# A change to a kernel

A Trainium2 kernel in raw Bass. Each change is traced through the code before it is run; then its result is given, and at the end why.

## The inputs

From the reference program:

~~~python
kernel_name = 'mk_early_fusion_d2_tok_img256_r4_02622d'
~~~

The reference program's inputs, by name, type and shape:

~~~text
x: float32 [8, 3, 64, 64]
txt: float32 [8, 77, 64]
L0_tok_ln1_g: float32 [192]
L0_tok_ln1_b: float32 [192]
L0_tok_W1: float32 [192, 64]
L0_tok_b1: float32 [64]
L0_tok_ln2_g: float32 [64]
L0_tok_ln2_b: float32 [64]
L0_tok_Wp1: float32 [64, 64]
L0_tok_bp1: float32 [64]
L0_tok_lnp_g: float32 [64]
L0_tok_lnp_b: float32 [64]
L0_tok_Wp2: float32 [64, 64]
L0_tok_bp2: float32 [64]
L0_attn_ln_g: float32 [64]
L0_attn_ln_b: float32 [64]
L0_attn_w_qkv: float32 [64, 768]
L0_attn_w_out: float32 [256, 64]
L0_attn_b_out: float32 [64]
L0_attn_res_kernel: float32 [8, 1, 33, 1]
L0_ffn_Wr: float32 [64, 8]
L0_ffn_br: float32 [8]
L0_ffn_ln_g: float32 [8, 64]
L0_ffn_ln_b: float32 [8, 64]
L0_ffn_W1: float32 [8, 64, 256]
L0_ffn_b1: float32 [8, 256]
L0_ffn_W2: float32 [8, 256, 64]
L0_ffn_b2: float32 [8, 64]
L1_attn_e: float32 [4, 512, 64]
L1_attn_p: float32 [512, 64]
L1_attn_ln_scale: float32 [64]
L1_attn_W_q: float32 [8, 64, 64]
L1_attn_W_k: float32 [8, 64, 64]
L1_attn_W_v: float32 [8, 64, 64]
L1_attn_W_o: float32 [64, 512]
L1_attn_gamma: float32 [1, 8, 1, 1]
L1_ffn_sW1: float32 [64, 64]
L1_ffn_sb1: float32 [64]
L1_ffn_sW2: float32 [64, 128]
L1_ffn_sb2: float32 [128]
L1_ffn_sW3: float32 [128, 64]
L1_ffn_sb3: float32 [64]
L1_ffn_eW1: float32 [4, 64, 128]
L1_ffn_eb1: float32 [4, 128]
L1_ffn_eW2: float32 [4, 128, 64]
L1_ffn_eb2: float32 [4, 64]
L1_ffn_eW3: float32 [4, 64, 64]
L1_ffn_eb3: float32 [4, 64]
L1_ffn_gW: float32 [64, 4]
L1_ffn_gb: float32 [4]
~~~

## The kernel

This version passes the check below. Parts that the changes do not touch are left out, as marked.

~~~python
import itertools
from contextlib import ExitStack
import numpy as np
import concourse.bass as bass
from concourse import mybir
F32 = mybir.dt.float32
F32R = mybir.dt.float32r
ALU = mybir.AluOpType
ACT = mybir.ActivationFunctionType
AX = mybir.AxisListType
B = 8
D = 64
# ... lines 13 to 23 left out
BP = B // 2
# ... lines 25 to 34 left out
NP = 270
TT = 90
NT = 3
# ... lines 38 to 43 left out
E1 = 4
# ... lines 45 to 93 left out
X_B1, X_SB2, X_EB1, X_EB2, X_GAM, X_GAR, X_BR, X_GB, X_S3, X_E2, X_E3, X_WO, X_F2, X_B2, X_SB3, X_EB3 = (
    0, 16, 17, 21, 23, 31, 33, 41, 45, 109, 365, 621, 749, 1773, 1777, 1778)
X_RB, X_GW = 1780, 1780 + 2 * E0
X_W = X_GW + 2 * E1
def program(nc, xpatch, txt, w1, ln1, vec, mat, wide, const, taps, out):
    with ExitStack() as ctx:
# ... lines 100 to 102 left out
        def sem(name):
            if name not in sems:
                sems[name] = nc.alloc_semaphore(name=name)
            return sems[name]
# ... lines 107 to 110 left out
        PS = ctx.enter_context(nc.psum_tensor("PS", [128, 8, 512], F32))
        CO = sb("CO", [128, C_W])
        VE = sb("VE", [128, V_W])
# ... lines 114 to 117 left out
        WI = sb("WI", [128, X_W])
# ... lines 119 to 143 left out
        def spin(n, bank=7, low=0):
# ... lines 145 to 152 left out
        def warm(function, n=0):
            nc.scalar.activation(WU[:, n:n + 1], CO[0:1, 0:1], function)
        S = ExitStack()
# ... lines 156 to 172 left out
        TA = -(-2 * U // 3)
# ... lines 174 to 183 left out
        with nc.Block() as block:
            @block.sync
            def _(sp):
# ... lines 187 to 194 left out
                sp.dma_start(WI[:, :], wide).then_inc(sem("wides"), 16)
# ... lines 196 to 208 left out
            def _(act):
# ... lines 210 to 214 left out
                def centred(k, dst, src, rows):
# ... lines 216 to 218 left out
                    nc.scalar.activation(dst[:, :], src, ACT.Identity, bias=MN[0:rows, k:k + 1]).then_inc(sem("w_cent"), 1)
# ... lines 220 to 234 left out
                nc.scalar.activation(TR[:, :], PS[:, 1, 0:HC], ACT.Sqrt, bias=col(CO, C_EPS)).then_inc(sem("p_std"), 1)
# ... lines 236 to 239 left out
                nc.scalar.activation(TQ[:, :], TC[:, :], ACT.Square, bias=CB[:, 0:1]).then_inc(sem("t2_sq"), 1)
                nc.scalar.activation(TB[:, :], TC[:, :], ACT.Identity, bias=CB[:, 0:1]).then_inc(sem("t2_b"), 1)
                act.wait_ge(sem("t2_var"), 1)
                nc.scalar.activation(TR[:, :], PS[:, 4, 0:HC], ACT.Sqrt, bias=col(CO, C_EPS)).then_inc(sem("t2_std"), 1)
# ... lines 244 to 249 left out
                nc.scalar.activation(TQ[:, :], PS[:, 5, 0:HC], ACT.Square, bias=CB[:, 1:2]).then_inc(sem("tp_sq"), 1)
                nc.scalar.activation(TB[:, :], PS[:, 5, 0:HC], ACT.Identity, bias=CB[:, 1:2]).then_inc(sem("tp_b"), 1)
                act.wait_ge(sem("tp_var"), 1)
                nc.scalar.activation(TR[:, :], PS[:, 6, 0:HC], ACT.Sqrt, bias=col(CO, C_EPS)).then_inc(sem("tp_std"), 1)
# ... lines 254 to 262 left out
                for n, t in ((1, True), (0, False)):
                    nc.scalar.activation(AI[:, n, :, :], PS[0:TA, 4, 0:12].rearrange("p (c k) -> p c k", c=2), ACT.Sqrt,
                                         scale=1.0 + EPS if t else 1.0,
                                         bias=col(CO, C_EPS2 if t else C_EPS, TA)).then_inc(sem("a_std"), 1)
# ... lines 267 to 274 left out
                for c in range(2):
# ... lines 276 to 281 left out
                    nc.scalar.activation(XAP[:, s, one + 1:one + 90], PL[:, s, 1:90], ACT.Identity, scale=V3[:, 0:1],
                                         bias=VE[:, V_BA:V_BA + 1])
                    nc.scalar.activation(XAP[:, s, one:one + 1], PL[:, s, 0:1], ACT.Identity, scale=V3[:, 0:1],
                                         bias=V3[:, 1:2])
# ... lines 286 to 300 left out
            def _(pe):
# ... lines 302 to 365 left out
                def spread(n, c, bank):
                    for g, cols in enumerate(spans):
                        last = nc.tensor.matmul(PS[:, bank, cols], AW[:, n, c, 2 * g:2 * g + 2, :].rearrange("p a d -> p (a d)"),
                                                ident[0:TA, 0:TA], start=True, stop=True)
                    last.then_inc(sem("a_spread"), 1)
                pe.wait_ge(sem("a_wide_first"), 1)
                spread(1, 0, 5)
                pe.wait_ge(sem("a_wide_second"), 1)
                spread(1, 1, 6)
                pe.wait_ge(sem("a_kept"), 2)
                pe.wait_ge(sem("a_wide_first"), 2)
                spread(0, 0, 1)
                pe.wait_ge(sem("a_wide_second"), 2)
                spread(0, 1, 2)
                spin(10)
            @block.vector
            def _(dve):
# ... lines 383 to 392 left out
                v.reciprocal(TR[:, :], TR[:, :]).then_inc(sem("p_rstd"), 1)
# ... lines 394 to 397 left out
                v.reciprocal(TR[:, :], TR[:, :]).then_inc(sem("t2_rstd"), 1)
# ... lines 399 to 402 left out
                v.reciprocal(TR[:, :], TR[:, :]).then_inc(sem("tp_rstd"), 1)
# ... lines 404 to 412 left out
                for n in (1, 0):
                    dve.wait_ge(sem("a_std"), 2 - n)
                    v.reciprocal(AI[:, n, :, :], AI[:, n, :, :]).then_inc(sem("a_inv"), 1)
# ... lines 416 to 419 left out
                for c in range(2):
                    dve.wait_ge(sem("a_spread"), c + 1)
                    v.tensor_tensor(A2[:, c, :], AC[:, c, :], PS[:, 5 + c, 0:2 * U], ALU.mult).then_inc(sem("a_norm"), 1)
                    s = slice(2 * c, 2 * c + 2)
# ... lines 424 to 438 left out
        KT = 2 * NT
        KS = BP * KT
        flat = AA[:, :, :, :].rearrange("p b h n -> p (b h n)")
        sizes = {"XM": BP * NP, "LSQ": BP * NP, "LCE": BP * NP, "LSW": KS * D, "WR": KS * E0, "RL": KS * E0, "RD": KS * E0,
                 "RT": KS * E0, "R1": KS * E0, "R2": KS * E0, "RE": KS * E0, "RM": 3 * KS, "LV": KS, "LST": 2 * KS}
        places = dict(zip(sizes, itertools.accumulate(sizes.values())))
        assert places["LST"] <= (B - 1) * H * SW
# ... lines 446 to 448 left out
        XM, LSQ, LCE = (within(n, 128, NP) for n in ("XM", "LSQ", "LCE"))
        LSW = within("LSW", TT, D)
        WR = flat[0:TT, places["WR"] - sizes["WR"]:places["WR"]]
        RL, RD, RT, R1, R2, RE = (within(n, TT, E0) for n in ("RL", "RD", "RT", "R1", "R2", "RE"))
        RM, LST = (within(n, TT, KS) for n in ("RM", "LST"))
        LV = flat[0:TT, places["LV"] - sizes["LV"]:places["LV"]]
        VARS, LOGITS = 6, 7
        def need(eng, *waits):
            for name, value in waits:
                if value > 0:
                    eng.wait_ge(sem(name), value)
        def tiles(g):
            return slice(g * TT, (g + 1) * TT)
        def centre(p, bank):
            return nc.tensor.matmul(PS[:, bank, 0:NP], CO[:, C_CEN:C_CEN + 128], HT[:, p, :], start=True, stop=True)
        def variances(p, bank, c):
            for g in range(NT):
# ... lines 466 to 474 stand in the diff
            for g in range(NT):
                k = p * KT + 2 * g
                last = nc.tensor.matmul(PS[:, bank, tiles(g)], LSW[:, k:k + 2, :].rearrange("p a d -> p (a d)"),
                                        ident[0:TT, 0:TT], start=True, stop=True)
            return last
        def squares(p, bank):
            return nc.scalar.activation(LSQ[:, p, :], PS[:, bank, 0:NP], ACT.Square)
        def roots(dst, src, twice):
            return nc.scalar.activation(dst, src, ACT.Sqrt, scale=1.0 + EPS if twice else 1.0,
                                        bias=col(CO, C_EPS2 if twice else C_EPS, TT))
        def widened(p, n):
            k = slice(p * KT, (p + 1) * KT)
            return nc.scalar.copy(LSW[:, k, :], LST[:, n, k].unsqueeze(2).broadcast_to([TT, KT, D]))
        def normalised(p, bank):
            return nc.vector.tensor_tensor(XM[:, p, :], LCE[:, p, :], PS[:, bank, 0:NP], ALU.mult)
        def turned(p, n, bank):
            for g in range(NT):
                c = (p * NT + g) * 2 * n
                last = nc.tensor.transpose(PS[0:2 * n, bank, tiles(g)], WR[:, c:c + 2 * n], ident[0:TT, 0:TT])
            return last
        def high_weights(p, n, bank):
            return nc.scalar.copy(WT[0:2 * n, p, :], PS[0:2 * n, bank, 0:NP])
        def low_weights(p, n, bank):
# ... lines 498 to 504 stand in the diff
            nc.vector.tensor_tensor(L, L, bias.unsqueeze(1).broadcast_to([TT, KS, n]), ALU.add
                                    ).then_inc(sem(tag + "_read"), 1)
            dve.wait_ge(sem(tag + "_read"), 2)
            nc.vector.tensor_reduce(RM[:, 0, :], L, AX.X, ALU.max).then_inc(sem(tag + "_read"), 1)
            dve.wait_ge(sem(tag + "_read"), 3)
            nc.vector.tensor_tensor(RD[:, :, 0:n], L, RM[:, 0, :].unsqueeze(2).broadcast_to([TT, KS, n]), ALU.subtract
                                    ).then_inc(sem(tag + "_sub"), 1)
        def router_dve(dve, tag, n, gates):
            v = nc.vector
            K = KS
# ... lines 515 to 519 left out
            wide = lambda x: x.unsqueeze(2).broadcast_to([TT, K, n])
            iota = CO[0:TT, C_IOTA:C_IOTA + n].unsqueeze(1).broadcast_to([TT, K, n])
            L, D_, T, O1, O2 = (x[:, :, 0:n] for x in (RL, RD, RT, R1, R2))
            top = RM[:, 0, :]
            for k, hot in enumerate((O1, O2)):
                step(v.tensor_tensor(T, L, wide(top), ALU.is_lt))
# ... lines 526 to 528 left out
                if k == 0:
                    step(v.scalar_tensor_tensor(out=L, in0=hot, scalar=-1e30, in1=L, op0=ALU.mult, op1=ALU.add))
                    step(v.tensor_reduce(RM[:, 2, :], L, AX.X, ALU.max))
# ... lines 532 to 534 left out
            if gates:
                step(v.tensor_reduce(RM[:, 1, :], RE[:, :, 0:n], AX.X, ALU.add))
                step(v.reciprocal(RM[:, 2, :], RM[:, 1, :]))
# ... lines 538 to 542 left out
            step(v.reciprocal(RM[:, 2, :], RM[:, 1, :]))
            v.tensor_tensor(WR[:, 0:K * n].rearrange("p (k n) -> p k n", n=n), T, wide(RM[:, 2, :]), ALU.mult
                            ).then_inc(sem(tag + "_w"), 1)
        def ranked(dve, tag, pairs, bank, part):
            v = nc.vector
            k = slice(pairs[0] * KT, (pairs[-1] + 1) * KT)
            n = len(pairs) * KT
# ... lines 550 to 556 left out
            wide = lambda x: x.unsqueeze(2).broadcast_to([TT, n, E0])
            iota = CO[0:TT, C_IOTA:C_IOTA + E0].unsqueeze(1).broadcast_to([TT, n, E0])
            L, T, O1, O2, apart = (x[:, k, :] for x in (RL, RT, R1, R2, RD))
            top, index, second = (RM[:, x, k] for x in range(3))
            def highest(hot, top):
                step(v.tensor_tensor(T, L, wide(top), ALU.is_lt))
# ... lines 563 to 565 left out
            if part == 0:
                step(v.tensor_tensor(L, PS[0:TT, bank, pairs[0] * KT * E0:(pairs[-1] + 1) * KT * E0].rearrange(
                    "p (k n) -> p k n", n=E0), wide(LST[:, 0, k]), ALU.mult))
                step(v.tensor_tensor(L, L, WI[0:TT, X_BR:X_BR + E0].unsqueeze(1).broadcast_to([TT, n, E0]), ALU.add))
                step(v.tensor_reduce(top, L, AX.X, ALU.max))
                highest(O1, top)
            else:
                step(v.scalar_tensor_tensor(out=L, in0=O1, scalar=-1e30, in1=L, op0=ALU.mult, op1=ALU.add))
                step(v.tensor_reduce(second, L, AX.X, ALU.max))
                highest(O2, second)
                step(v.tensor_tensor(apart, O1, O2, ALU.subtract))
                step(v.tensor_tensor(O1, O1, O2, ALU.add))
# ... lines 578 to 620 stand in the diff
        VU = ts("VU", [128, 3, 2, H * DH])
        M3 = ts("M3", [NL, 2, 4])
        E3 = ts("E3", [NL, H, U])
        Z3 = ts("Z3", [NL, 4, H])
        P3 = ts("P3", [128, 2, H, NL])
        M1 = ts("M1", [UT, 4, 4])
# ... lines 627 to 639 left out
        MX = ts("MX", [NL, 4, 4])
        ZZ = ts("ZZ", [NL, 2, 3, 2 * H])
# ... lines 642 to 656 left out
        SMALL = slice(NL, SW)
# ... lines 658 to 667 left out
        with nc.Block() as block:
            @block.tensor
            def _(pe):
                def project(b):
                    if b > 1:
                        pe.wait_ge(sem("f_pt"), upto(b - 1, 2, 2))
                    elif b:
# ... lines 675 to 689 left out
                def scores3(b):
# ... lines 691 to 697 left out
                    for hh in range(2):
                        for r in range(4):
                            rows = slice(32 * r, 32 * r + 32)
# ... lines 701 to 703 left out
                def scores1(b):
# ... lines 705 to 709 left out
                    for hh in range(2):
                        for t in range(2):
                            for r in range(4):
                                rows = slice(32 * r, 32 * r + 32)
# ... lines 714 to 833 left out
                def centred():
                    pe.wait_ge(sem("f_pt"), upto(B - 1, 2, 2))
                    pe.wait_ge(sem("f_res"), upto(2 * len(EARLY) - 1, 3, 3))
                    for p in EARLY:
                        centre(p, p).then_inc(sem("d_centred"), 1)
                def spreads():
                    for p in EARLY:
                        pe.wait_ge(sem("d_squared"), p + 1)
                        variances(p, NORMS, KT * p).then_inc(sem("d_var"), 1)
                def router():
                    pe.wait_ge(sem("d_rooted"), 2)
                    for p in EARLY:
                        pe.wait_ge(sem("d_kept"), p + 1)
                        logits(p, WI[:, X_RB:X_RB + 2 * E0], E0, NORMS).then_inc(sem("d_logit"), 1)
                def scales():
                    for p in EARLY:
                        pe.wait_ge(sem("d_widened"), p + 1)
                        spread(p, p).then_inc(sem("d_spread"), 1)
# ... lines 852 to 977 left out
                centre(BP - 1, 0).then_inc(sem("d_centred"), 1)
                pe.wait_ge(sem("d_squared"), BP)
                variances(BP - 1, 1, KT * (BP - 1)).then_inc(sem("d_var"), 1)
                spin(6, NORMS)
            @block.scalar
            def _(act):
# ... lines 984 to 987 left out
                def exps3(b, first=0, end=H):
                    act.wait_ge(sem("f_m3"), upto(b, 1, 1))
                    for h in range(first, end):
                        r, hh = h % 4, h // 4
                        last = nc.scalar.activation(E3[:, h, :], PS[0:NL, bank(b, r), hh * U:(hh + 1) * U], ACT.Exp,
                                                    bias=M3[:, hh, r:r + 1], accum_out=Z3[:, 1, h:h + 1])
                    if end == H:
                        last.then_inc(sem("f_e3"), 1)
                def exps1(b, k):
# ... lines 997 to 1001 left out
                    for r in (2 * k, 2 * k + 1):
                        for hh in range(2):
                            for t in range(2):
                                h, c = 4 * hh + r, (2 * hh + t) * NL
                                last = nc.scalar.activation(E1_[:, h, t, :], PS[0:UT, r, c:c + NL], ACT.Exp,
                                                            bias=M1[:, r, 2 * hh + t:2 * hh + t + 1],
# ... lines 1008 to 1089 left out
                def squared():
                    for p in EARLY:
                        act.wait_ge(sem("d_centred"), p + 1)
                        squares(p, p).then_inc(sem("d_squared"), 1)
                    warm(ACT.Sqrt)
                def rooted(pairs, bank):
                    k = slice(pairs[0] * KT, (pairs[-1] + 1) * KT)
                    act.wait_ge(sem("d_var"), pairs[-1] + 1)
                    for n, twice in enumerate((False, True)):
                        roots(LST[:, n, k], PS[0:TT, bank, k], twice).then_inc(sem("d_rooted"), 1)
                def widths():
                    act.wait_ge(sem("d_inv"), 1)
                    for p in EARLY:
                        widened(p, 1).then_inc(sem("d_widened"), 1)
# ... lines 1104 to 1125 left out
                def halved(p):
# ... lines 1127 to 1129 left out
                    for r in range(2):
                        for g in range(4):
                            h = 4 * g + r
                            last = nc.scalar.activation(EE[:, p % 2, h, :], PS[0:NL, SCORES + r, g * KP:g * KP + NL], ACT.Exp,
                                                        bias=MX[:, r, g:g + 1], accum_out=ZZ[:, p % 2, 0, h:h + 1])
# ... lines 1135 to 1169 left out
                squares(BP - 1, 0).then_inc(sem("d_squared"), 1)
                rooted(LATE, 1)
            @block.gpsimd
            def _(pool):
# ... lines 1174 to 1193 left out
                def normalised(i):
                    p, own = i // 2, slice(i % 2 * H, (i % 2 + 1) * H)
                    pool.wait_ge(sem("n_zr"), p + 1)
                    pool.wait_ge(sem("n_e0"), p + 1)
                    nc.gpsimd.tensor_tensor(AA[0:NL, i, :, 0:NL], EE[:, p % 2, own, :],
                                            ZR[:, p % 2, own].unsqueeze(2).broadcast_to([NL, H, NL]),
                                            ALU.mult).then_inc(sem("n_a"), 1)
# ... lines 1201 to 1218 left out
            def _(dve):
# ... lines 1220 to 1250 left out
                def inverse3(b):
                    dve.wait_ge(sem("f_z3"), upto(b, 4, 3))
                    v.reciprocal(Z3[:, 0, :], Z3[:, 3, :]).then_inc(sem("f_z3"), 1)
# ... lines 1254 to 1261 left out
                def inverse1(b):
                    e1 = E1_[:, :, :, :].rearrange("p h t n -> p (h t) n")
                    dve.wait_ge(sem("f_z1"), upto(b, 2, 1))
                    v.reciprocal(Z1[:, 2, :], Z1[:, 1, :]).then_inc(sem("f_z1"), 1)
# ... lines 1266 to 1289 left out
                def kept(p, bank):
                    dve.wait_ge(sem("d_squared"), p + 1)
                    v.tensor_copy(LCE[:, p, :], PS[:, bank, 0:NP]).then_inc(sem("d_kept"), 1)
# ... lines 1293 to 1295 left out
                def inverted():
                    k = slice(0, len(EARLY) * KT)
                    dve.wait_ge(sem("d_rooted"), 2)
                    v.reciprocal(LST[:, :, k], LST[:, :, k]).then_inc(sem("d_inv"), 1)
# ... lines 1300 to 1303 left out
                def rescaled():
                    for p in EARLY:
                        dve.wait_ge(sem("d_spread"), p + 1)
                        normalised(p, p).then_inc(sem("d_done"), 1)
# ... lines 1308 to 1360 left out
                def summed(i):
# ... lines 1362 to 1371 left out
                    v.reciprocal(z[:, 2, :], z[:, 1, :]).then_inc(sem("n_z"), 1)
# ... lines 1373 to 1405 left out
                v.reciprocal(RC[:, :], CT[:, :]).then_inc(sem("n_rc"), 1)
# ... lines 1407 to 1422 left out
        S = ExitStack()
# ... lines 1424 to 1452 left out
        ACC, MADE = (0, 7), 5
# ... lines 1454 to 1464 left out
        with nc.Block() as block:
            @block.tensor
            def _(pe):
# ... lines 1468 to 1478 left out
                def weights(s, t):
# ... lines 1480 to 1530 left out
                def query(n, s):
                    if s == 0:
                        need(pe, ("d_x", n + 1), ("d_vr", n), ("d_ls", n))
                    elif n:
# ... lines 1535 to 1554 left out
                def by_token(n, k):
                    need(pe, ("d_ks", n + 1) if k else ("d_pr", 2 * n + 2))
                    for r, c in diagonal:
                        g = (2 * r + c) * D
                        last = nc.tensor.matmul(PS[HALVES[c], MADE + r, :], XZ[HALVES[r], n, g:g + D],
                                                W2[HALVES[r], k, :, :].rearrange("p h d -> p (h d)"), start=True, stop=True)
                    last.then_inc(sem("d_v" if k else "d_k"), 1)
                def rest(n):
                    need(pe, ("d_vm", n + 1))
                    for j in range(2):
                        for c in range(2):
                            last = nc.tensor.matmul(PS[HALVES[c], MADE, 0:4 * D].rearrange("p (k t d) -> p k t d", k=2, t=2),
# ... lines 1567 to 1603 left out
                def piece(n, name):
                    if name == "keys":
                        by_token(n, 0)
                    elif name == "values":
                        by_token(n, 1)
                    elif name == "rest":
                        rest(n)
                    elif name[:5] == "query":
# ... lines 1612 to 1614 left out
                def body(b):
                    for m in range(UNITS):
                        if m < LAST:
                            scores(b, m + 1)
                        elif b + 1 < B:
                            scores(b + 1, 0)
                        for what, name in PIECES[m]:
                            if what:
# ... lines 1623 to 1628 stand in the diff
                    if s == 1:
                        pe.wait_ge(sem("e_widened"), 1)
                        spread(BP - 1, 5).then_inc(sem("e_spread"), 1)
                    for p in range(BP - 1):
                        if after(s, p) == 0:
                            need(pe, ("m_s", 3 * (p + 1)), ("m_wb", t))
                            halves(GATE, YA[:, p % 2, :, :], True, True).then_inc(sem("f_half"), 1)
                        if after(s, p) == 1:
                            need(pe, ("f_sum", p + 1), ("m_wb", t))
                            centre(p, GATE).then_inc(sem("f_centred"), 1)
                        if after(s, p) == 2:
                            need(pe, ("f_squared", p + 1), ("m_wb", t))
                            variances(p, GATE + 1, 0).then_inc(sem("f_var"), 1)
# ... lines 1642 to 1649 left out
                    if s >= LAG:
# ... lines 1651 to 1657 left out
                        weights(s, t)
# ... lines 1659 to 1669 left out
                for p in range(2):
                    need(pe, ("f_widened", p + 1), ("m_g", 2 * E0 * BP))
                    spread(p, 2 + p).then_inc(sem("f_spread"), 1)
                own_sum(PAIRS - 1)
                need(pe, ("f_sum", BP))
                centre(BP - 1, 1).then_inc(sem("f_centred"), 1)
                query(0, 0)
                need(pe, ("f_squared", BP), ("m_wb", STEPS))
                variances(BP - 1, GATE + 1, 0).then_inc(sem("f_var"), 1)
# ... lines 1679 to 1681 left out
                for p in (2, 3):
                    need(pe, ("f_widened", p + 1), ("f_done", p - 1))
                    spread(p, 6 - p).then_inc(sem("f_spread"), 1)
# ... lines 1685 to 1690 left out
                spin(4, MADE)
            @block.scalar
            def _(act):
                def gelu(p, j):
# ... lines 1695 to 1697 left out
                    nc.scalar.activation(GE[:, ring(p, j), :, :], PS[:, HIDDEN + 2 * (j % 2):HIDDEN + 2 * (j % 2) + 2, 0:NP],
                                         ACT.Gelu, bias=FB1[:, j:j + 1]).then_inc(sem("m_g"), 1)
                def rooted(pairs):
                    need(act, ("f_lv", pairs[-1] + 1))
                    k = slice(pairs[0] * KT, (pairs[-1] + 1) * KT)
                    roots(LST[:, 0, k], LV[:, k], True).then_inc(sem("f_rooted"), 1)
                def widths(pairs, n):
                    need(act, ("f_inv", n))
                    for p in pairs:
                        widened(p, 0).then_inc(sem("f_widened"), 1)
# ... lines 1708 to 1713 left out
                def keys(n):
                    need(act, ("d_k", n + 1), ("d_k2", n))
                    nc.scalar.activation(KQ[:, :].rearrange("p (t n) -> p t n", t=2), PS[:, MADE:MADE + 2, :], ACT.Square
                                         ).then_inc(sem("d_ks"), 1)
                def values(n):
                    need(act, ("d_v", n + 1), ("d_pv", UNITS * (n - 1)))
                    nc.scalar.copy(VM[:, n % 2, :, :], PS[:, MADE:MADE + 2, :]).then_inc(sem("d_vm"), 1)
                def rest(n):
                    need(act, ("d_l", n + 1), ("d_lk", n), ("d_pv", UNITS * (n - 1)))
                    nc.scalar.activation(LS[:, :], PS[:, MADE, 0:2 * D], ACT.Square).then_inc(sem("d_ls"), 1)
                    nc.scalar.copy(VR[:, n % 2, :, :], PS[:, MADE, 2 * D:4 * D].rearrange("p (t d) -> p t d", t=2)
# ... lines 1725 to 1737 left out
                def body(b):
                    for m in range(UNITS):
                        if b + 1 < B:
                            if m < 2:
                                squared(b + 1, m)
                            if m == 2:
                                keys(b + 1)
# ... lines 1745 to 1757 stand in the diff
                        if after(s, p) == 1:
                            need(act, ("f_centred", p + 1))
                            squares(p, GATE).then_inc(sem("f_squared"), 1)
                    for k in range(4):
                        gelu(s // PAIRS, 4 * (s % PAIRS) + k)
                        if s == 0 and k == 1:
                            need(act, ("e_inv", 1))
                            widened(BP - 1, 1).then_inc(sem("e_widened"), 1)
# ... lines 1766 to 1773 left out
                squares(2, GATE).then_inc(sem("f_squared"), 1)
                rescaled((0, 1), 1)
                need(act, ("f_centred", 4))
                squares(3, 1).then_inc(sem("f_squared"), 1)
# ... lines 1778 to 1780 left out
                widths((2, 3), 2)
                warm(ACT.Exp)
                keys(0)
                values(0)
                exps(0, 0)
# ... lines 1786 to 1791 stand in the diff
            @block.vector
            def _(dve):
                v = nc.vector
                def summed(p, bank):
                    need(dve, ("f_half", p + 1))
                    v.tensor_tensor(HT[:, p, :], PS[:, bank, 0:NP], HT[:, p, :], ALU.add).then_inc(sem("f_sum"), 1)
                def centred(p, bank):
                    need(dve, ("f_squared", p + 1))
                    v.tensor_copy(LCE[:, p, :], PS[:, bank, 0:NP]).then_inc(sem("f_kept"), 1)
                def varied(p):
                    need(dve, ("f_var", p + 1))
                    v.tensor_copy(LV[:, p * KT:(p + 1) * KT], PS[0:TT, GATE + 1, 0:KT]).then_inc(sem("f_lv"), 1)
                def inverted(n, pairs):
                    need(dve, ("f_rooted", n))
                    k = slice(pairs[0] * KT, (pairs[-1] + 1) * KT)
                    v.reciprocal(LST[:, 0, k], LST[:, 0, k]).then_inc(sem("f_inv"), 1)
                def rescaled(p, bank):
                    need(dve, ("f_spread", p + 1), ("f_kept", p + 1))
                    normalised(p, bank).then_inc(sem("f_done"), 1)
# ... lines 1811 to 1813 left out
                def weighted(t):
                    p, q = divmod(t, PAIRS)
                    need(dve, ("m_y", t + 1), ("m_wb", t + 1), ("m_s", 3 * (p - 1) + 1 + q // 2 if p else 0))
                    v.scalar_tensor_tensor(out=YW[:, q, :, :], in0=PS[:, OUT:OUT + 2, 0:NP], scalar=WI[:, X_B2 + q:X_B2 + q + 1],
# ... lines 1818 to 1821 left out
                def norms(n):
# ... lines 1823 to 1846 left out
                def gathered(b):
                    need(dve, ("d_pv", UNITS * (b + 1)), ("d_res", b))
# ... lines 1849 to 1851 left out
                def body(b):
                    for m in range(UNITS):
                        if m < LAST:
                            clamp(b, m + 1)
                        if b + 1 < B:
                            if m < 2:
                                paired(b + 1, m)
                            if m == 2:
                                norms(b + 1)
# ... lines 1861 to 1866 stand in the diff
                need(dve, ("e_inv", 1), ("e_logit", 1))
                ranked(dve, "e", LATE, LOGITS, 0)
                ranked(dve, "e", LATE, LOGITS, 1)
                need(dve, ("e_spread", 1))
                normalised(BP - 1, 5).then_inc(sem("e_done"), 1)
                need(dve, ("r_tanh", 1))
                v.scalar_tensor_tensor(out=RT, in0=RD, scalar=0.5, in1=RM[:, 1, :].unsqueeze(2).broadcast_to([TT, KS, E0]),
# ... lines 1874 to 1903 left out
                norms(0)
# ... lines 1905 to 1913 left out
                v.tensor_tensor(mine, RU[HALVES[o], :], mine, ALU.add).then_inc(sem("d_res"), 1)
            @block.gpsimd
            def _(pool):
                def spread_out(b):
# ... lines 1918 to 1920 left out
                    for k, half in enumerate(HALVES):
# ... lines 1922 to 1925 left out
                def residual(b):
# ... lines 1927 to 1933 left out
                    nc.gpsimd.tensor_tensor(mine, RU[own, :], mine, ALU.add).then_inc(sem("d_res"), 1)
                    pool.wait_ge(sem("d_res"), b + 1)
# ... lines 1936 to 1963 left out
        S = ExitStack()
        H1 = ts("H1", [128, BP, E1, 2, NP])
# ... lines 1966 to 1983 left out
        for use in ORDER:
# ... lines 1985 to 1992 left out
        with nc.Block() as block:
            @block.sync
            def _(sp):
                for p in range(BP):
                    need(sp, emptied("final", p))
                    for o in range(2):
                        sp.dma_start(out[2 * p + o:2 * p + o + 1, 0:2 * TT, :].rearrange("b (t p) d -> p (b t) d", p=TT),
                                     OS[:, p, o, 0:2, :]).then_inc(sem("g_put"), 16)
                        sp.dma_start(out[2 * p + o:2 * p + o + 1, 2 * TT:N, :].rearrange("b p d -> p (b d)"),
                                     OS[0:N - 2 * TT, p, o, 2, :]).then_inc(sem("g_put"), 16)
                sp.wait_ge(sem("g_put"), 32 * B)
            @block.gpsimd
            def _(pool):
                for p in range(BP):
                    nc.gpsimd.tensor_tensor(HF[:, p, :], HT[:, p, :], WI[:, X_SB3:X_SB3 + 1].broadcast_to([128, NP]),
# ... lines 2008 to 2015 left out
            def _(pe):
                def room(name, p):
# ... lines 2018 to 2020 left out
                    elif n == 2:
                        need(pe, ("h_done", BP))
                    elif n == 3:
                        need(pe, ("k_read", 1))
                    return banks(name, p)
                def first(p, e):
                    if e == 0:
                        need(pe, ("h_done", p + 1))
                    bank = room(f"first{e}", p)
                    for o, half in enumerate(HALVES):
# ... lines 2031 to 2039 left out
                def shared2(p):
                    need(pe, emptied("shared1", p))
                    bank = room("shared2", p)
                    for o, half in enumerate(HALVES):
# ... lines 2044 to 2046 left out
                def second(p, q):
                    need(pe, emptied(f"first{2 * q}", p), emptied(f"first{2 * q + 1}", p))
                    bank = room(f"second{q}", p)
                    for o in range(2):
                        for c in range(2):
                            e = 2 * q + c
                            last = nc.tensor.matmul(PS[c * D:(c + 1) * D, bank + o, 0:NP],
                                                    WI[:, X_E2 + e * D:X_E2 + (e + 1) * D], H1[:, p, e, o, :],
# ... lines 2055 to 2064 left out
                def third(p, q):
                    need(pe, emptied(f"second{q}", p))
                    bank = room(f"third{q}", p)
                    for o in range(2):
                        last = nc.tensor.matmul(PS[:, bank + o, 0:NP], WI[:, X_E3 + q * 128:X_E3 + (q + 1) * 128],
                                                H2[:, p % 2, q, o, :], start=True, stop=True)
                    last.then_inc(sem("g_full"), 1)
                def final(p):
                    need(pe, ("g_ga", p + 1), ("g_hf", p + 1), emptied("shared2", p))
                    bank = room("final", p)
                    for o in range(2):
                        for t in range(NT):
                            fin = PS[0:TT, bank + o, t * D:(t + 1) * D]
                            nc.tensor.matmul(fin, S2[:, p, o, tiles(t)], WI[:, X_S3:X_S3 + D], start=True, stop=False)
# ... lines 2079 to 2081 left out
                def turn(k):
                    need(pe, ("k_w", 1))
                    bank = room("turn", k)
                    for m in range(2):
                        last = turned(2 * k + m, E1, bank + m)
# ... lines 2087 to 2094 left out
                def later_and_first(p, ahead):
# ... lines 2096 to 2099 left out
                    gate(p, 0)
                    shared1(ahead)
                    gate(p, 1)
                    first(ahead, 2)
                    third(p, 0)
                    first(ahead, 3)
# ... lines 2106 to 2112 stand in the diff
                turn(1)
                later_and_first(0, 2)
                later_and_first(1, 3)
                for q in range(2):
                    for p in (2, 3):
                        second(p, q)
# ... lines 2119 to 2127 left out
            def _(act):
                def first(p, e):
                    need(act, filled(f"first{e}", p))
                    bank = banks(f"first{e}", p)
                    nc.scalar.activation(H1[:, p, e, :, :], PS[:, bank:bank + 2, 0:NP], ACT.Relu,
                                         bias=WI[:, X_EB1 + e:X_EB1 + e + 1]).then_inc(sem("g_act"), 1)
                def shared1(p):
                    need(act, filled("shared1", p))
                    nc.scalar.activation(S1[:, p, :], PS[:, banks("shared1", p), 0:NP], ACT.Relu,
                                         bias=VE[:, V_SB1:V_SB1 + 1]).then_inc(sem("g_act"), 1)
                def second(p):
                    need(act, filled("second0", p))
                    bank = banks("second0", p)
                    nc.scalar.activation(H2[:, p % 2, 0, :, :], PS[:, bank:bank + 2, 0:NP], ACT.Relu,
                                         bias=WI[:, X_EB2:X_EB2 + 1]).then_inc(sem("g_act"), 1)
# ... lines 2143 to 2148 left out
                def final(p):
                    need(act, filled("final", p))
                    bank = banks("final", p)
                    nc.scalar.copy(OS[:, p, :, :, :], PS[0:TT, bank:bank + 2, 0:NT * D].rearrange("p b (t d) -> p b t d", t=NT)
                                   ).then_inc(sem("g_act"), 1)
                def shared2(p):
                    need(act, filled("shared2", p))
                    bank = banks("shared2", p)
                    nc.scalar.activation(S2[:, p, :, :], PS[:, bank:bank + 2, 0:NP], ACT.Relu,
                                         bias=WI[:, X_SB2:X_SB2 + 1]).then_inc(sem("g_act"), 1)
                def later_and_first(p, ahead):
                    second(p)
                    first(ahead, 0)
                    gate(p, 0)
                    shared1(ahead)
# ... lines 2164 to 2170 stand in the diff
                shared1(0)
                need(act, ("k_sub", 1))
                nc.scalar.activation(RE[:, :, 0:E1], RD[:, :, 0:E1], ACT.Exp).then_inc(sem("k_exp"), 1)
                first(0, 2)
                first(0, 3)
                shared2(0)
# ... lines 2177 to 2180 left out
                nc.scalar.activation(RE[:, :, 0:E1], RD[:, :, 0:E1], ACT.Exp).then_inc(sem("k_gexp"), 1)
# ... lines 2182 to 2184 left out
                for k in range(2):
                    need(act, filled("turn", k))
                    for m in range(2):
                        high_weights(2 * k + m, E1, banks("turn", k) + m).then_inc(sem("k_high"), 1)
# ... lines 2189 to 2198 left out
            def _(dve):
                v = nc.vector
                def first(p, e):
                    need(dve, filled(f"first{e}", p))
                    bank = banks(f"first{e}", p)
                    v.tensor_scalar(H1[:, p, e, :, :], PS[:, bank:bank + 2, 0:NP], WI[:, X_EB1 + e:X_EB1 + e + 1], 0.0,
                                    ALU.add, ALU.max).then_inc(sem("g_dve"), 1)
                def shared2(p):
                    need(dve, filled("shared2", p))
                    bank = banks("shared2", p)
                    v.tensor_scalar(S2[:, p, :, :], PS[:, bank:bank + 2, 0:NP], WI[:, X_SB2:X_SB2 + 1], 0.0,
                                    ALU.add, ALU.max).then_inc(sem("g_dve"), 1)
                def second(p):
                    need(dve, filled("second1", p))
                    bank = banks("second1", p)
                    v.tensor_scalar(H2[:, p % 2, 1, :, :], PS[:, bank:bank + 2, 0:NP], WI[:, X_EB2 + 1:X_EB2 + 2], 0.0,
                                    ALU.add, ALU.max).then_inc(sem("g_dve"), 1)
                def third(p, q):
                    need(dve, filled(f"third{q}", p), emptied(f"gate{q}", p), ("g_ga", p - 1))
                    bank = banks(f"third{q}", p)
                    v.scalar_tensor_tensor(out=YG[:, p % 2, q, :, :], in0=PS[:, bank:bank + 2, 0:NP],
                                           scalar=WI[:, X_EB3 + q:X_EB3 + q + 1], in1=GB[:, p % 2, q, :, :],
                                           op0=ALU.add, op1=ALU.mult).then_inc(sem("g_dve"), 1)
                def turn(k):
                    bank = banks("turn", k)
                    for m in range(2):
                        need(dve, ("k_high", 2 * k + m + 1))
                        last = low_weights(2 * k + m, E1, bank + m)
                    last.then_inc(sem("g_dve"), 1)
                def later_and_first(p, ahead):
                    second(p)
                    first(ahead, 1)
                    third(p, 0)
# ... lines 2232 to 2238 stand in the diff
                later_and_first(0, 2)
                later_and_first(1, 3)
                second(2)
                second(3)
                for q in range(2):
# ... lines 2244 to 2248 left out
def kernel(**inputs):
# ... lines 2250 to 2284 left out
    spread = lambda w: np.concatenate([np.concatenate([w, none(w)], 1), np.concatenate([none(w), w], 1)], 0)
    wide = np.concatenate([
# ... lines 2287 to 2293 left out
        a["L1_ffn_eb3"].reshape(2, 128).T, spread(a["L0_ffn_Wr"]), spread(a["L1_ffn_gW"])], 1)
# ... lines 2295 to 2302 left out
~~~

## The check

Each version is built for the chip and then run in the instruction-level simulator with its race detector on. The run must end, and the outputs must be finite and agree with the reference within bounds. A version can fail by a data race, a semaphore race, a deadlock, NaN or inf, wrong values, a read of memory that it has not written, or a refusal by the build. The simulator fills memory that was never written with NaN and refuses most reads of bytes that still belong to an earlier tile. The race detector takes semaphore waits and drains, with what follows from them, as order. Queue order serves between TensorE's matmuls and transposes, except in the row-tile case below; on another engine it does not order a compute instruction's write after an earlier compute instruction's read, whatever the distance. It also counts as data races, when nothing orders them, two engines on one PSUM bank and 32-partition quadrant, reads included; two matmuls from different row tiles of one tiling mode into one bank and quadrant; and two Pool instructions in which different Q7 cores both read or both write the same 16 partitions, the cores being counted from each operand's start partition. A wait on an engine's compute instruction covers its earlier compute instructions. Most reads of SBUF or PSUM bytes last written under another tensor's name are refused, padding included.

## Change 1, to the kernel above

~~~diff
--- before.py
+++ after.py
@@ -466,9 +466,9 @@
                 last = nc.tensor.matmul(PS[0:TT, bank, c + 2 * g:c + 2 * g + 2], LSQ[:, p, tiles(g)],
                                         CO[:, C_AVG:C_AVG + 2 * D:D], start=True, stop=True)
             return last
-        def logits(p, weights, n, bank=LOGITS):
+        def logits(p, weights, n, bank=LOGITS, low=0):
             for g in range(NT):
-                c = (p * NT + g) * 2 * n
+                c = low + (p * NT + g) * 2 * n
                 last = nc.tensor.matmul(PS[0:TT, bank, c:c + 2 * n], LCE[:, p, tiles(g)], weights, start=True, stop=True)
             return last
         def spread(p, bank):
@@ -498,7 +498,7 @@
             return nc.vector.tensor_tensor(WT[32:32 + 2 * n, p, :], PS[0:2 * n, bank, 0:NP], WT[0:2 * n, p, :], ALU.subtract)
         def router_read(dve, tag, bias, n):
             L = RL[:, :, 0:n]
-            nc.vector.tensor_tensor(L, PS[0:TT, LOGITS, 0:KS * n].rearrange("p (k n) -> p k n", n=n),
+            nc.vector.tensor_tensor(L, PS[0:TT, VARS, KS:KS + KS * n].rearrange("p (k n) -> p k n", n=n),
                                     LST[:, 0, :].unsqueeze(2).broadcast_to([TT, KS, n]), ALU.mult
                                     ).then_inc(sem(tag + "_read"), 1)
             dve.wait_ge(sem(tag + "_read"), 1)
@@ -578,43 +578,52 @@
                 step(v.tensor_tensor(top, top, second, ALU.subtract), "_gap")
         FIRST_PART = 7
         EARLY, LATE = range(BP - 1), range(BP - 1, BP)
-        def norm_pe(pe, tag, weights, n):
-            for p in range(BP):
-                centre(p, p).then_inc(sem(tag + "_centred"), 1)
-            for p in range(BP):
-                pe.wait_ge(sem(tag + "_squared"), p + 1)
-                variances(p, VARS, KT * p).then_inc(sem(tag + "_var"), 1)
-            for p in range(BP):
-                pe.wait_ge(sem(tag + "_kept"), p + 1)
-                logits(p, weights, n).then_inc(sem(tag + "_logit"), 1)
-            for p in range(BP):
-                pe.wait_ge(sem(tag + "_widened"), p + 1)
-                if p >= 2:
-                    pe.wait_ge(sem(tag + "_done"), p - 1)
-                spread(p, 4 + p % 2).then_inc(sem(tag + "_spread"), 1)
-        def norm_act(act, tag, twice):
-            for p in range(BP):
-                act.wait_ge(sem(tag + "_centred"), p + 1)
-                squares(p, p).then_inc(sem(tag + "_squared"), 1)
-            act.wait_ge(sem(tag + "_var"), BP)
-            for n, t in enumerate(twice):
-                roots(LST[:, n, :], PS[0:TT, VARS, 0:KS], t).then_inc(sem(tag + "_rooted"), 1)
-            act.wait_ge(sem(tag + "_inv"), 1)
-            for p in range(BP):
-                widened(p, len(twice) - 1).then_inc(sem(tag + "_widened"), 1)
-        def norm_dve(dve, tag, norms, router, bias, n):
-            for p in range(BP):
-                dve.wait_ge(sem(tag + "_squared"), p + 1)
-                nc.vector.tensor_copy(LCE[:, p, :], PS[:, p, 0:NP]).then_inc(sem(tag + "_kept"), 1)
-            dve.wait_ge(sem(tag + "_rooted"), norms)
-            nc.vector.reciprocal(LST[:, 0:norms, :], LST[:, 0:norms, :]).then_inc(sem(tag + "_inv"), 1)
-            dve.wait_ge(sem(tag + "_inv"), 1)
-            dve.wait_ge(sem(tag + "_logit"), BP)
+        def norm_pe(pe, weights, n):
+            centre(BP - 1, LOGITS).then_inc(sem("h_centred"), 1)
+            for p in range(2):
+                pe.wait_ge(sem("h_widened"), p + 1)
+                spread(p, 4 + p).then_inc(sem("h_spread"), 1)
+            pe.wait_ge(sem("h_squared"), 1)
+            variances(BP - 1, VARS, KT * (BP - 1)).then_inc(sem("h_var"), 1)
+            pe.wait_ge(sem("h_kept"), 1)
+            logits(BP - 1, weights, n, VARS, KS).then_inc(sem("h_logit"), 1)
+        def norm_pe_last(pe):
+            for p in range(2, BP):
+                pe.wait_ge(sem("h_widened"), p + 1)
+                pe.wait_ge(sem("h_done"), p - 1)
+                spread(p, 4 + p % 2).then_inc(sem("h_spread"), 1)
+        def norm_act(act):
+            early = slice(0, (BP - 1) * KT)
+            late = slice((BP - 1) * KT, KS)
+            roots(LST[:, 0, early], PS[0:TT, VARS, early], False).then_inc(sem("h_rooted"), 1)
+            act.wait_ge(sem("h_centred"), 1)
+            squares(BP - 1, LOGITS).then_inc(sem("h_squared"), 1)
+            for p in range(BP - 1):
+                act.wait_ge(sem("h_inv"), 1)
+                widened(p, 0).then_inc(sem("h_widened"), 1)
+            act.wait_ge(sem("h_var"), 1)
+            roots(LST[:, 0, late], PS[0:TT, VARS, late], False).then_inc(sem("h_rooted"), 1)
+            act.wait_ge(sem("h_inv"), 2)
+            widened(BP - 1, 0).then_inc(sem("h_widened"), 1)
+        def norm_dve(dve, router, bias, n):
+            early = slice(0, (BP - 1) * KT)
+            late = slice((BP - 1) * KT, KS)
+            dve.wait_ge(sem("h_rooted"), 1)
+            nc.vector.reciprocal(LST[:, 0, early], LST[:, 0, early]).then_inc(sem("h_inv"), 1)
+            dve.wait_ge(sem("h_squared"), 1)
+            nc.vector.tensor_copy(LCE[:, BP - 1, :], PS[:, LOGITS, 0:NP]).then_inc(sem("h_kept"), 1)
+            for p in range(2):
+                dve.wait_ge(sem("h_spread"), p + 1)
+                normalised(p, 4 + p).then_inc(sem("h_done"), 1)
+            dve.wait_ge(sem("h_rooted"), 2)
+            nc.vector.reciprocal(LST[:, 0, late], LST[:, 0, late]).then_inc(sem("h_inv"), 1)
+            dve.wait_ge(sem("h_logit"), 1)
+            dve.wait_ge(sem("h_inv"), 2)
             router_read(dve, router, bias, n)
-            for p in range(BP):
-                dve.wait_ge(sem(tag + "_spread"), p + 1)
-                dve.wait_ge(sem(tag + "_kept"), p + 1)
-                normalised(p, 4 + p % 2).then_inc(sem(tag + "_done"), 1)
+            for p in range(2, BP):
+                dve.wait_ge(sem("h_spread"), p + 1)
+                dve.wait_ge(sem("h_kept"), 1)
+                normalised(p, 4 + p % 2).then_inc(sem("h_done"), 1)
         S = ExitStack()
         QM = ts("QM", [128, 2, UL])
         KM = ts("KM", [128, 2, UL])
@@ -1623,6 +1632,14 @@
                                 weigh(b, m)
                             if name and b + 1 < B:
                                 piece(b + 1, name)
+                        if b + 1 == B:
+                            if 0 < m < BP:
+                                need(pe, ("l_squared", m), ("l_kept", m))
+                                variances(m - 1, VARS, KT * (m - 1))
+                                logits(m - 1, WI[:, X_GW:X_GW + 2 * E1], E1, VARS, KS)
+                            if m < BP - 1:
+                                need(pe, ("d_res", 2 * m + 2))
+                                centre(m, MADE).then_inc(sem("l_centred"), 1)
                 logits(BP - 1, WI[:, X_RB:X_RB + 2 * E0], E0).then_inc(sem("e_logit"), 1)
                 for s in range(STEPS + LAG):
                     t = s - LAG
@@ -1745,13 +1762,14 @@
                         if m < LAST:
                             exps(b, m + 1)
                         if b + 1 < B:
-                            if m == 2:
-                                pass
                             if m == 3:
                                 values(b + 1)
                             if m == LAST:
                                 rest(b + 1)
                                 exps(b + 1, 0)
+                        elif m < BP - 1:
+                            need(act, ("l_centred", m + 1))
+                            squares(m, MADE).then_inc(sem("l_squared"), 1)
                 warm(ACT.Gelu)
                 for s in range(STEPS):
                     for p in range(BP - 1):
@@ -1786,6 +1804,7 @@
                 rest(0)
                 for b in range(B):
                     body(b)
+                warm(ACT.Sqrt)
                 need(act, ("d_acc", B))
                 own, other = HALVES[(B - 1) % 2], HALVES[B % 2]
                 nc.scalar.copy(RU[own, :], RS[other, :]).then_inc(sem("d_turn"), 1)
@@ -1861,6 +1880,9 @@
                             if m == LAST:
                                 clamp(b + 1, 0)
                                 last_norms(b + 1)
+                        elif m < BP - 1:
+                            need(dve, ("l_squared", m + 1))
+                            v.tensor_copy(LCE[:, m, :], PS[:, MADE, 0:NP]).then_inc(sem("l_kept"), 1)
                     gathered(b)
                 last_pair = slice((BP - 1) * KT, BP * KT)
                 v.reciprocal(LST[:, :, last_pair], LST[:, :, last_pair]).then_inc(sem("e_inv"), 1)
@@ -2106,7 +2128,8 @@
                     third(p, 1)
                     shared2(ahead)
                     final(p)
-                norm_pe(pe, "h", WI[:, X_GW:X_GW + 2 * E1], E1)
+                norm_pe(pe, WI[:, X_GW:X_GW + 2 * E1], E1)
+                norm_pe_last(pe)
                 firsts(0)
                 firsts(1)
                 turn(0)
@@ -2164,7 +2187,7 @@
                     gate(p, 1)
                     first(ahead, 2)
                     final(p)
-                norm_act(act, "h", [False])
+                norm_act(act)
                 warm(ACT.Exp)
                 first(0, 0)
                 first(0, 1)
@@ -2232,7 +2255,7 @@
                     first(ahead, 3)
                     third(p, 1)
                     shared2(ahead)
-                norm_dve(dve, "h", 1, "k", WI[0:TT, X_GB:X_GB + E1], E1)
+                norm_dve(dve, "k", WI[0:TT, X_GB:X_GB + E1], E1)
                 router_dve(dve, "k", E1, True)
                 turn(0)
                 turn(1)
~~~

### Trace

1. The diff, hunk by hunk.
 - `logits` gains `low`, a column offset into its PSUM bank.
 - `router_read` reads `PS[0:TT, VARS, KS:KS + KS * n]` (bank 6) in place of `LOGITS` (bank 7).
 - `norm_pe`, `norm_act` and `norm_dve` are rewritten for tag h: pairs 0 to 2 arrive with variances and logits already in bank 6, and only pair 3 is centred, in bank 7. `norm_pe_last` is new.
 - The PE `body` gains centre, variances and logits for pairs 0 to 2 in the last batch, in `MADE` (5) and `VARS` (6), with `l_centred`.
 - The ACT `body` gains `squares(m, MADE)` with `l_squared`, and a `pass` goes. `warm(ACT.Sqrt)` is added after the bodies.
 - The DVE `body` gains copies into `LCE` with `l_kept`.
 - The three call sites in the final block follow.

2. Columns. `KT` = 6, `BP` = 4, so `KS` = 24. Variances of pair p lie at 6p to 6p+5, so 0 to 23 in all. Logits with n = `E1` = 4 lie at 24 + (3p + g)·8. Pair 0, g 0 starts at 24, and pair 3, g 2 starts at 112 and ends at 119. `router_read` takes 24:120, which is 96 columns = `KS * n`. The layouts agree and fit 512 columns. The matmuls use `start=True`, and the Trainium skill's PSUM page says such a start clears written bits, not data, so earlier columns keep their values.

3. The last `body`, b = 7. At m = 0, PE waits `d_res` 2 and runs `centre(0, 5)`. ACT waits `l_centred` 1 and squares from bank 5. DVE waits `l_squared` 1 and copies from bank 5. At m = 1, PE waits `l_squared` 1 and `l_kept` 1, writes bank 6, waits `d_res` 4, then runs `centre(1, 5)`. At m = 3, it waits for 3 and 3 and runs variances and logits of pair 2; no further centre follows. Bank 5 has one engine at a time in this cycle.

4. Could `centre(0, MADE)` meet an older read of bank 5? ACT's `rest(7)` reads it in body 6 at `m == LAST`, just before `exps(7, 0)`. The waits of `scores` and `weigh` in body 7 are left out, so the printed lines neither show nor refute the cover. `query` waits `d_vr` and `d_ls` before its own writing, which suggests that ACT is the reader to wait for. No fault is established here.

5. Is `HT` of pairs 0 to 2 complete? `need(pe, ("d_res", 2 * m + 2))` asks for 2, 4, 6, the batches 2m and 2m+1 counted in order. The increment by DVE comes only at the end. The rest of `residual` is left out.

6. `LCE`, `LSQ` under their old readers: ACT writes `LSQ` after `l_centred`, an increment by PE that comes after every earlier PE variances. DVE writes `LCE` after `l_squared`, which carries that PE order along, PE logits included, and with it the earlier `normalised` completions that PE waited for. These close.

7. Bank 6 into the final block: variances and logits of pairs 0 to 2 carry no increment, yet `norm_act` reads bank 6 with no wait. The end of the previous `nc.Block()` separates them, just as the old `norm_pe` read `HT` at the block's start with no wait. `spin(4, MADE)` touches bank 5 only.

8. Progress in the final block. ACT: roots early (`h_rooted` 1), wait `h_centred` 1, squares, wait `h_inv` 1, widened 0 to 2, wait `h_var` 1, roots late (`h_rooted` 2), wait `h_inv` 2, widened 3. DVE: `h_inv` 1, `h_kept` 1, normalised 0 and 1 after `h_spread` 1 and 2, wait `h_rooted` 2, `h_inv` 2, wait `h_logit` 1, `router_read`, normalised 2 and 3. PE: centre, spreads 0 and 1, variances, logits, spreads 2 and 3 behind `h_done` 1 and 2. Each wait has its supplier ahead of it, so there is no cycle.

9. Bank 6 sharing, first half: may `variances(BP - 1, VARS, ...)` meet ACT's roots early on bank 6? PE first does `pe.wait_ge(sem("h_squared"), 1)`, and squares comes after roots early on ACT. A wait on that instruction covers the earlier one. Ordered.

10. Bank 6 sharing, second half: may `logits(BP - 1, weights, n, VARS, KS)` meet ACT's roots late? PE issues variances with `h_var`, then only `pe.wait_ge(sem("h_kept"), 1)`, then writes bank 6, partitions 0 to 89, columns 96 to 119. `h_kept` is DVE's copy, which waits `h_squared` and precedes `normalised(0, 4)`; it says nothing about `h_rooted` 2. It is usually met long before, since ACT has three widenings and DVE the copy.

11. Meanwhile ACT does `act.wait_ge(sem("h_var"), 1)` and `roots(LST[:, 0, late], PS[0:TT, VARS, late], False)`, a read of bank 6, partitions 0 to 89, columns 18 to 23. ACT does not wait `h_logit`, and PE does not wait `h_rooted` 2 before logits. So both are released by the same variances and nothing orders them. The columns differ, but the PSUM page says a collision goes by bank and quadrant, disjoint columns included.

12. Does any chain close it? PE's waits before logits are `h_widened` 1 and 2, `h_squared` 1 and `h_kept` 1, and none of them follows roots late. DVE's wait `h_rooted` 2 stands after its `h_kept` copy, so `h_kept` does not carry it to PE. By contrast, the earlier block's `router()` has `pe.wait_ge(sem("d_rooted"), 2)` before logits into `NORMS`, the bank its variances used. The old h code kept variances in 6 and logits in 7, so it needed no such wait. The suspicion stands.

13. DVE's `router_read` of bank 6 waits `h_logit` 1 and `h_rooted` 2, so it is clear of both others.

14. Weighing: steps 10 to 12 give a PE write and an ACT read on one bank and the same quadrants with no order on any schedule. Step 4 is only unseen. Values would likely be right, and no hang arises. The forecast is a data race on PSUM bank 6 in the final block.

Verdict before the run: it fails with a data race (chance of passing: 5 in 100).

### Result

The version failed with a data race.

~~~text
PsumBankConflict: PSUM bank conflict (core 0): Activation READ(PS) and the earlier PE WRITE(PS) both use PSUM bank 6, partitions 0-31, and nothing orders them: the earlier instruction is PE instruction #3690 and engine Activation is only synchronized with PE instructions through #3687.
Prior Instruction I-8163 :  PE Matmult out=[dt.float32@PS_set+3184:[[4096, 90], [1, 8]]] in=[dt.float32@WI_set+1796:[[1804, 128], [1, 8]], dt.float32@AA_set+3150:[[7872, 128], [1, 90]]] start_tensor_calc=True stop_tensor_calc=True tile_size=(128, 128) tile_position=(0, 0)  update:S[h_logit]++1
Current Instruction I-8488 : ACT Activation wait:S[h_var]>=1 out=[dt.float32@AA_set+6234:[[7872, 90], [1, 6]]] in=[dt.float32@PS_set+3090:[[4096, 90], [1, 6]], dt.float32@CO_set+643:[[1864, 90], [1, 1]], 1, 0] func=ActivationFunctionType.Sqrt  update:S[h_rooted]++1
~~~

## Trying a fix

Steps 10 to 12 found it. PE's #3690 is pair 3's last logits matmul, 3184 = 6·512 + 112; Activation reads 3090, column 18, synchronized only through #3687, the last variance matmul. PE needs `h_rooted` 2 before these logits, as `router()` waits `d_rooted` 2.

~~~diff
--- before.py
+++ after.py
@@ -587,4 +587,5 @@
             variances(BP - 1, VARS, KT * (BP - 1)).then_inc(sem("h_var"), 1)
             pe.wait_ge(sem("h_kept"), 1)
+            pe.wait_ge(sem("h_rooted"), 2)
             logits(BP - 1, weights, n, VARS, KS).then_inc(sem("h_logit"), 1)
         def norm_pe_last(pe):
~~~

The second `h_rooted` increment completes the late roots, so the logits come after that read of bank 6. It needs `h_var` 1, issued earlier by PE, and three widenings after `h_inv` 1; none needs `h_logit`, so no cycle arises. `router_read` still waits for `h_logit` 1. The main risk is a later fault hidden by this one, such as reuse of bank 6 after `router_read`, likely covered by the wait for `k_read` 1. Chance of passing: 88 in 100.

The patched version passed the check.

The run confirms that the wait for `h_rooted` 2 closes the conflict and that no second fault hid behind it in the simulator; the patched version was not run on a chip. It cures the fault and gives up the overlap of these logits with the late `roots`. An ACT wait for `h_logit` 1 before those `roots` would also order them. The cover by `k_read` 1 rests on a left-out bank table, as "likely" admits.

## Why change 1 failed

The deciding rule, from the check and the Trainium skill's PSUM page, is that accesses by two engines with no order between them conflict by bank and quadrant, whatever the columns. The old h code read variances in bank 6 and wrote logits in bank 7, so `h_var` sufficed there. On a chip, an overlap would raise `PSUM_COLLISION` and can corrupt the read; not run there.

The trace in hindsight. The forecast before the first run was right. Steps 10 and 11 decided it, and step 12 found no closing chain.

Step 14's "Values would likely be right" need not hold on a chip: where the two accesses overlap, the PSUM page says colliding reads mostly return wrong data.

Step 4 left the bank 5 doubt open on left-out lines. The patched version keeps those lines and draws no objection, which settles it for the simulator only. Step 6 rested partly on unprinted waits for the earlier `normalised` reads, and step 7 on the block boundary. The remark in step 10 that `h_kept` is "usually met long before" is a guess about timing.

To carry over. When a change moves a second matmul result into a PSUM bank and 32-partition quadrant that another engine reads after a signal, check that waits, directly or through a chain, order the read after the added write or the added write after the read, even where the columns are disjoint.
